# A change to a kernel

A Trainium2 kernel in Tile for eight cores. Each change is traced through the code before it is run; then its result is given, and at the end why.

## The inputs

From the reference program:

~~~python
kernel_name = 'mk_adaln_d1_jaxref_r4_70e246'
_drawn_inputs = setup_float32
def setup_float32(seed: int=0):
    np.random.seed(seed)
    _w = jnp.asarray
    def _L0_attn_setup():
        import jax, jax.numpy as jnp
        import numpy as np
        N_HEADS = 16
        D_MODEL = 256
        SEQ_LEN = 512
        BATCH = 4
        key = jax.random.key(0)
        k1, k2, k3 = jax.random.split(key, 3)
        std = 1.0 / np.sqrt(D_MODEL)
        x = jax.random.normal(k1, (BATCH, SEQ_LEN, D_MODEL), dtype=jnp.float32)
        w_qkv = std * jax.random.normal(k2, (D_MODEL, 3 * D_MODEL), dtype=jnp.float32)
        w_o = std * jax.random.normal(k3, (D_MODEL, D_MODEL), dtype=jnp.float32)
        return {'x': x, 'w_qkv': w_qkv, 'w_o': w_o}
    _L0_attn_in = _L0_attn_setup()
    def _L0_ffn_setup():
        import jax, jax.numpy as jnp
        import numpy as np
        N_EXPERTS = 8
        TOP_K = 2
        D_MODEL = 256
        HIDDEN = 1024
        ROUTED_H = 256
        BATCH, SEQ = (2, 1024)
        key = jax.random.key(0)
        ks = jax.random.split(key, 8)
        std = 0.02
        return {'x': jax.random.normal(ks[0], (BATCH, SEQ, D_MODEL), dtype=jnp.float32), 'w12': std * jax.random.normal(ks[1], (N_EXPERTS, 2 * ROUTED_H, D_MODEL), dtype=jnp.float32), 'w3': std * jax.random.normal(ks[2], (N_EXPERTS, D_MODEL, ROUTED_H), dtype=jnp.float32), 'shared_w1': std * jax.random.normal(ks[3], (HIDDEN, D_MODEL), dtype=jnp.float32), 'shared_w2': std * jax.random.normal(ks[4], (HIDDEN, D_MODEL), dtype=jnp.float32), 'shared_w3': std * jax.random.normal(ks[5], (D_MODEL, HIDDEN), dtype=jnp.float32), 'router_w': std * jax.random.normal(ks[6], (N_EXPERTS, D_MODEL), dtype=jnp.float32), 'expert_bias': jnp.zeros((N_EXPERTS,), dtype=jnp.float32)}
    _L0_ffn_in = _L0_ffn_setup()
    _L0_c = _w((lambda *s: np.random.randn(*s).astype(np.float32) * 0.05)(8, 256))
    _L0_wmod = _w((lambda *s: np.random.randn(*s).astype(np.float32) * 0.05)(256, 6 * 256) * 256 ** (-0.5))
    _d = {'L0_attn_x': _L0_attn_in['x'], 'L0_attn_w_qkv': _L0_attn_in['w_qkv'], 'L0_attn_w_o': _L0_attn_in['w_o'], 'L0_ffn_w12': _L0_ffn_in['w12'], 'L0_ffn_w3': _L0_ffn_in['w3'], 'L0_ffn_shared_w1': _L0_ffn_in['shared_w1'], 'L0_ffn_shared_w2': _L0_ffn_in['shared_w2'], 'L0_ffn_shared_w3': _L0_ffn_in['shared_w3'], 'L0_ffn_router_w': _L0_ffn_in['router_w'], 'L0_ffn_expert_bias': _L0_ffn_in['expert_bias'], 'L0_c': _L0_c, 'L0_wmod': _L0_wmod}
    _x0 = _d['L0_attn_x']
    _d['L0_attn_x'] = jax.random.normal(jax.random.fold_in(jax.random.key(0), 1), (8, 1024, 256), dtype=_x0.dtype)
    del _x0
    return _d
def setup_float32(seed=0):
    import zlib
    import numpy as np
    out = dict(_drawn_inputs(seed))
    spreads = {'L0_ffn_expert_bias': (0.0, 0.8)}
    factors = {'L0_ffn_w12': 8.0,
     'L0_ffn_w3': 8.0,
     'L0_ffn_shared_w1': 6.794,
     'L0_ffn_shared_w2': 6.728,
     'L0_ffn_shared_w3': 6.709,
     'L0_ffn_router_w': 8.0}
    for name, (base, spread) in spreads.items():
        noise = np.random.default_rng([zlib.crc32(name.encode()), seed]).standard_normal(out[name].shape)
        drawn = base * np.exp(spread * noise) if base else spread * noise
        out[name] = jnp.asarray(drawn.astype(out[name].dtype))
    for name, factor in factors.items():
        out[name] = (out[name] * factor).astype(out[name].dtype)
    return out
def setup_inputs():
    return {k: jnp.asarray(v).astype(jnp.bfloat16) for k, v in setup_float32(0).items()}
~~~

## The kernel

This version passes the check below.

~~~python
from concourse import mybir
import concourse.bass as bass
BF = mybir.dt.bfloat16
F32 = mybir.dt.float32
U32 = mybir.dt.uint32
ALU = mybir.AluOpType
AF = mybir.ActivationFunctionType
AX = mybir.AxisListType
CORES = ("core_a", "core_b", "hbm")
W = 2304
def input_shard_spec():
    return {
        "L0_attn_x": (CORES, None, None),
        "L0_c": (CORES, None),
        "L0_ffn_w12": (CORES, None, None),
        "L0_ffn_w3": (CORES, None, None),
        "L0_ffn_shared_w1": (CORES, None),
        "L0_ffn_shared_w2": (CORES, None),
        "L0_ffn_shared_w3": (None, CORES),
    }
def kernel(tc, ins, outs):
    nc = tc.nc
    out = outs[0]
    x_d = ins["L0_attn_x"]
    c_d = ins["L0_c"]
    wqkv_d, wo_d = ins["L0_attn_w_qkv"], ins["L0_attn_w_o"]
    w12_d, w3_d = ins["L0_ffn_w12"], ins["L0_ffn_w3"]
    s1_d, s2_d, s3_d = ins["L0_ffn_shared_w1"], ins["L0_ffn_shared_w2"], ins["L0_ffn_shared_w3"]
    rw_d, eb_d, wmod_d = ins["L0_ffn_router_w"], ins["L0_ffn_expert_bias"], ins["L0_wmod"]
    V, S, G, T = nc.vector, nc.scalar, nc.gpsimd, nc.tensor
    ALLC = [list(range(8))]
    with tc.sbuf_pool(name="const", bufs=1) as cp, tc.sbuf_pool(name="work", bufs=3) as wp, \
            tc.sbuf_pool(name="pt", bufs=5) as ptp, tc.sbuf_pool(name="hb", bufs=3) as hbp, \
            tc.tile_pool(name="dram", bufs=1, space=bass.MemoryType.DRAM) as dp, \
            tc.psum_pool(name="ps_sc", bufs=2) as ps_sc, tc.psum_pool(name="ps_o", bufs=1) as ps_o, \
            tc.psum_pool(name="ps_m", bufs=3) as ps_m, \
            tc.manual_schedule(engines={mybir.EngineType.PE, mybir.EngineType.Activation, mybir.EngineType.Pool, mybir.EngineType.DVE}):
        x_sb = cp.tile([128, 8, 256], BF, name="x_sb")
        xv = x_d[0, :, :].rearrange("(t p) d -> p t d", p=128)
        cT = cp.tile([128, 2], BF, name="cT")
        wmod = cp.tile([128, 2, 1536], BF, name="wmod")
        wmv = wmod_d[:, :].rearrange("(k p) n -> p k n", p=128)
        wqkv = cp.tile([128, 2, 16, 48], BF, name="wqkv")
        wn = cp.tile([128, 4, 256], BF, name="wn")
        wn3 = cp.tile([128, 2, 256], BF, name="wn3")
        ws1 = cp.tile([128, 256], BF, name="ws1")
        ws2 = cp.tile([128, 256], BF, name="ws2")
        ws3 = cp.tile([128, 2, 128], BF, name="ws3")
        rw = cp.tile([8, 256], BF, name="rw")
        eb = cp.tile([128, 8], BF, name="eb")
        wo = cp.tile([128, 2, 256], BF, name="wo")
        nc.sync.dma_start(out=x_sb[:, 0:2, :], in_=xv[:, 0:2, :])
        nc.scalar.dma_start(out=cT[:], in_=c_d[0, :].rearrange("(k p) -> p k", p=128))
        nc.sync.dma_start(out=x_sb[:, 2:8, :], in_=xv[:, 2:8, :])
        nc.scalar.dma_start(out=wmod[:, :, 0:512], in_=wmv[:, :, 0:512])
        nc.sync.dma_start(out=wqkv[:], in_=wqkv_d[:, :].rearrange("(k p) (h c) -> p k h c", p=128, h=16))
        nc.sync.dma_start(out=wn[:], in_=w12_d[0, :, :].rearrange("(a p) d -> p a d", p=128))
        nc.sync.dma_start(out=wn3[:], in_=w3_d[0, :, :].rearrange("(a p) d -> p a d", p=128))
        nc.sync.dma_start(out=ws1[:], in_=s1_d[:, :])
        nc.sync.dma_start(out=ws2[:], in_=s2_d[:, :])
        nc.sync.dma_start(out=ws3[:], in_=s3_d[:, :].rearrange("(a p) h -> p a h", p=128))
        nc.sync.dma_start(out=wmod[:, :, 512:1536], in_=wmv[:, :, 512:1536])
        nc.sync.dma_start(out=wo[:], in_=wo_d[:, :].rearrange("(k p) n -> p k n", p=128))
        nc.sync.dma_start(out=rw[:], in_=rw_d[:, :])
        nc.sync.dma_start(out=eb[:], in_=eb_d[:].partition_broadcast(128))
        warm = cp.tile([128, 512], BF, name="warm")
        V.memset(warm[:], 0.0)
        neghalf = cp.tile([128, 2], F32, name="neghalf")
        G.memset(neghalf[:], -0.5)
        ident = cp.tile([128, 128], BF, name="ident")
        G.affine_select(out=ident[:], in_=warm[:, 0:128], pattern=[[-1, 128]], base=0, channel_multiplier=1,
                        compare_op=ALU.not_equal, fill=1.0)
        tload = cp.tile([128, 1], F32, name="tload")
        S.activation(tload[:], warm[:, 0:1], AF.Exp)
        z = cp.tile([128, 8, 256], BF, name="z")
        hT = cp.tile([128, 2, 1024], BF, name="hT", tag="hT")
        wqp = cp.tile([128, 2, 16, 32], BF, name="wqp")
        wkp = cp.tile([128, 2, 16, 32], BF, name="wkp")
        VO = cp.tile([128, 8, 16, 17], BF, name="VO")
        QT = cp.tile([128, 4, 1024], BF, name="QT", tag="QT")
        KT = cp.tile([128, 4, 1024], BF, name="KT")
        AT = cp.tile([128, 2, 1024], BF, name="AT")
        x1 = cp.tile([128, 8, 256], F32, name="x1")
        h2T = cp.tile([128, 2, 1024], BF, name="h2T")
        modc = cp.tile([128, 8], F32, name="modc")
        gabs = cp.tile([128, 512], F32, name="gabs")
        gbc = cp.tile([128, 512], BF, name="gbc")
        wsh = cp.tile([128, W], BF, name="wsh")
        wall = cp.tile([128, 8, W], BF, name="wall")
        gB = [cp.tile([128, 8, 256], BF, name=f"gB{i}") for i in range(2)]
        g_d = dp.tile([4, 8, 256], BF, name="g_d")
        identf = cp.tile([128, 128], F32, name="identf")
        iota8 = cp.tile([128, 2, 8], F32, name="iota8")
        pwm = ps_m.tile([128, 512], F32, name="pwm", tag="m")
        for _ in range(18):
            T.matmul(pwm[:], warm[:, 0:128], warm[:], start=True, stop=True)
        sF = cp.tile([128, 2], F32, name="sF")
        S.activation(sF[:], cT[:], AF.Exp, scale=-1.0)
        for k in range(2):
            S.copy(wqp[:, k, :, 0:16], wqkv[:, k, :, 0:16])
            S.mul(wqp[:, k, :, 16:32], wqkv[:, k, :, 0:16], -1.0)
            S.copy(wkp[:, k, :, 0:16], wqkv[:, k, :, 16:32])
            S.mul(wkp[:, k, :, 16:32], wqkv[:, k, :, 16:32], -1.0)
        V.tensor_scalar_add(sF[:], sF[:], 1.0)
        V.reciprocal(sF[:], sF[:])
        V.tensor_tensor(out=sF[:], in0=sF[:], in1=cT[:], op=ALU.mult)
        sT = cp.tile([128, 2, 2], BF, name="sT")
        V.tensor_copy(sT[:, 0, :], sF[:])
        V.tensor_tensor(out=sT[:, 1, :], in0=sF[:], in1=sT[:, 0, :], op=ALU.subtract)
        def mod_cols(cols, base):
            pm = ps_m.tile([128, 512], F32, name="pm", tag="m")
            for i, col in enumerate(cols):
                for k in range(2):
                    T.matmul(pm[:, i:i + 1], wmod[:, k, col:col + 128], sT[:, 0, k:k + 1], start=(k == 0), stop=(k == 1))
            V.tensor_copy(modc[:, base:base + 2], pm[:, 0:2])
            V.tensor_scalar_add(modc[:, base + 2:base + 4], pm[:, 2:4], 1.0)
        def ln_stats(src, tp):
            mv = wp.tile([128, 2, 2], F32, name="mv", bufs=4)
            for u in range(2):
                st = wp.tile([128, 6], F32, name="st")
                V.bn_stats(out=st[:], in_=src[:, 2 * tp + u, :])
                V.bn_aggr(out=mv[:, u, :], in_=st[:])
            rs = wp.tile([128, 2], F32, name="rs", bufs=4)
            G.tensor_scalar(out=rs[:], in0=mv[:, :, 1], scalar1=1e-5, scalar2=None, op0=ALU.add)
            G.tensor_tensor(out=rs[:], in0=rs[:], in1=neghalf[:], op=ALU.pow)
            return mv, rs
        lns = {}
        def ln1(tp):
            mv, rs = lns[tp]
            for u in range(2):
                t = 2 * tp + u
                V.tensor_scalar(out=z[:, t, :], in0=x_sb[:, t, :], scalar1=mv[:, u, 0:1], scalar2=rs[:, u:u + 1],
                                op0=ALU.subtract, op1=ALU.mult)
        def proj(b, first):
            ts = slice(256 * b, 256 * b + 256)
            pt = ps_m.tile([128, 2, 256], BF, name="pt", tag="m")
            for u in range(2):
                for k in range(2):
                    T.transpose(pt[:, k, 128 * u:128 * u + 128], z[:, 2 * b + u, 128 * k:128 * k + 128], ident[:])
            for k in range(2):
                V.tensor_scalar(out=hT[:, k, ts], in0=pt[:, k, :], scalar1=modc[:, 2 + k:3 + k],
                                scalar2=modc[:, k:k + 1], op0=ALU.mult, op1=ALU.add)
            yield 330, 1000
            for g in range(4):
                pq = ps_m.tile([128, 2, 256], F32, name="pq", tag="m")
                for i, wsrc in enumerate((wqp, wkp)):
                    for k in range(2):
                        T.matmul(pq[:, i, :], wsrc[:, k, 4 * g:4 * g + 4, :].rearrange("p h c -> p (h c)"),
                                 hT[:, k, ts], start=(k == 0), stop=(k == 1))
                V.tensor_copy(QT[:, g, ts], pq[:, 0, :])
                if b < 2:
                    S.copy(KT[:, g, ts], pq[:, 1, :])
                else:
                    V.tensor_copy(KT[:, g, ts], pq[:, 1, :])
                yield 525, 0
                if g == 0:
                    pv = ps_m.tile([128, 2, 16, 16], F32, name="pv", tag="m")
                    for u in range(2):
                        t = 2 * b + u
                        for k in range(2):
                            T.matmul(pv[:, u], hT[:, k, 128 * t:128 * t + 128], wqkv[:, k, :, 32:48],
                                     start=(k == 0), stop=(k == 1))
                    V.tensor_copy(VO[:, 2 * b:2 * b + 2, :, 0:16].rearrange("p t h c -> p (t h) c"),
                                  pv[:].rearrange("p t h c -> p (t h) c"))
                    yield 525, 0
        lns[0] = ln_stats(x_sb, 0)
        lns[1] = ln_stats(x_sb, 1)
        mod_cols([0, 128, 256, 384], 0)
        ln1(0)
        pj = proj(0, True)
        next(pj)
        lns[2] = ln_stats(x_sb, 2)
        next(pj)
        G.memset(VO[:, :, :, 16:17], 1.0)
        ln1(1)
        next(pj)
        G.tensor_copy(identf[:], ident[:])
        for e in range(8):
            G.memset(iota8[:, :, e:e + 1], float(e))
        def weights():
            blocks = []
            for k in range(2):
                for a in range(4):
                    blocks.append((wn[:, a, 128 * k:128 * k + 128], 512 * k + 128 * a))
            for hc in range(2):
                for a in range(2):
                    blocks.append((wn3[:, a, 128 * hc:128 * hc + 128], 1024 + 256 * hc + 128 * a))
            for k in range(2):
                blocks.append((ws1[:, 128 * k:128 * k + 128], 1536 + 128 * k))
            for k in range(2):
                blocks.append((ws2[:, 128 * k:128 * k + 128], 1792 + 128 * k))
            for a in range(2):
                blocks.append((ws3[:, a, :], 2048 + 128 * a))
            for q in range(0, 18, 4):
                nb = min(4, 18 - q)
                pw = ps_m.tile([128, 512], BF, name="pwt", tag="m")
                for i in range(nb):
                    T.transpose(pw[:, 128 * i:128 * i + 128], blocks[q + i][0], ident[:])
                c0 = blocks[q][1]
                if q % 8:
                    V.tensor_copy(wsh[:, c0:c0 + 128 * nb], pw[:, 0:128 * nb])
                else:
                    S.copy(wsh[:, c0:c0 + 128 * nb], pw[:, 0:128 * nb])
                yield 330, 0
            with tc.collective(replica_groups=ALLC, shared_outs=[wall[:]], sems=1) as cc:
                cc.remote_dma_broadcast_einops(wall[:], wsh[:], remote_sem=cc.sems[0], repeat="R p f -> S p R f")
                cc.wait_inc(cc.sems[0], 16, acquire=[wall[:]])
        gb2 = cp.tile([128, 256], BF, name="gb2")
        rwT = cp.tile([128, 2, 8], BF, name="rwT")
        def gating():
            mod_cols([768, 896, 1024, 1152], 4)
            sB = cp.tile([128, 2, 2, 128], BF, name="sB")
            V.tensor_copy(sB[:].rearrange("p a k n -> p (a k) n"),
                          sT[:].rearrange("p a (k o) -> p (a k) o", o=1).to_broadcast([128, 4, 128]))
            yield 250, 600
            pg = ps_m.tile([128, 512], F32, name="pg", tag="m")
            for i, col in enumerate([512, 1280]):
                for q in range(4):
                    T.matmul(pg[:, 256 * i:256 * i + 256], sB[:, q // 2, q % 2, :], wmod[:, q % 2, col:col + 256],
                             start=(q == 0), stop=(q == 3))
            sg = cp.tile([128, 512], F32, name="sg")
            V.tensor_scalar(out=sg[:], in0=pg[:], scalar1=0.0, scalar2=2.0, op0=ALU.is_ge, op1=ALU.mult)
            S.activation(gabs[:], pg[:], AF.Abs)
            yield 1300, 0
            V.tensor_scalar_max(gabs[:], gabs[:], 0.25)
            V.scalar_tensor_tensor(out=gbc[:], in0=sg[:], scalar=-1.0, in1=gabs[:], op0=ALU.add, op1=ALU.mult)
            V.tensor_tensor(out=wo[:], in0=wo[:], in1=gbc[:, None, 0:256].to_broadcast([128, 2, 256]), op=ALU.mult)
            V.tensor_scalar_mul(gb2[:], gbc[:, 256:512], 0.5)
            yield 0, 0
            pr = ps_m.tile([128, 2, 8], BF, name="pr", tag="m")
            for k in range(2):
                T.transpose(pr[:, k, :], rw[:, 128 * k:128 * k + 128], ident[0:8, 0:8])
            V.tensor_copy(rwT[:], pr[:])
            yield 100, 0
        def fold():
            for r in range(8):
                G.tensor_tensor(out=wall[:, r, 2048:2304], in0=wall[:, r, 2048:2304], in1=gb2[:], op=ALU.mult)
                yield
            for r in range(8):
                for i in range(2):
                    c0 = 1024 + 256 * i
                    G.tensor_tensor(out=wall[:, r, c0:c0 + 256], in0=wall[:, r, c0:c0 + 256], in1=gb2[:], op=ALU.mult)
                    yield
        steps = [(b, g, ktp, jp) for b in range(4) for g in range(4) for ktp in range(b + 1) for jp in range(2)]
        tiles, po, ats = {}, {}, {}
        def qk(s):
            b, g, ktp, jp = s
            diag = ktp == b
            sc = ps_sc.tile([128, 2, 512], F32, name="sc", tag="sc")
            for kk in range(2):
                kt = 2 * ktp + kk
                q0 = 256 * b + (128 if diag and kk else 0)
                n = 256 * b + 256 - q0
                for jj in range(2):
                    j = 2 * jp + jj
                    T.matmul(sc[:, jj, 256 * kk:256 * kk + n], KT[32 * j:32 * j + 32, g, 128 * kt:128 * kt + 128],
                             QT[32 * j:32 * j + 32, g, q0:q0 + n], start=True, stop=True)
            ncol = 384 if diag else 512
            p = ptp.tile([128, 2, 512], BF, name="ptile", tag="pt")
            S.activation(p[:, :, 0:ncol], sc[:, :, 0:ncol], AF.Exp, scale=1.0 / 32.0)
            if diag:
                pd = p[:].rearrange("p j (a c) -> p j a c", c=256)[:, :, :, 0:128]
                G.affine_select(out=pd, in_=pd, pattern=[[0, 2], [0, 2], [1, 128]],
                                base=0, channel_multiplier=-1, compare_op=ALU.is_ge, fill=0.0)
            tiles[s] = p
        def pv(s):
            b, g, ktp, jp = s
            diag = ktp == b
            first = ktp == 0 and jp == 0
            if first:
                po[b, g] = ps_o.tile([128, 2, 4, 17], F32, name="po", tag="o")
                if g == 0:
                    ats[b] = wp.tile([128, 2, 256], BF, name="at")
            o, p = po[b, g], tiles.pop(s)
            for kk in range(2):
                kt = 2 * ktp + kk
                for jj in range(2):
                    j = 2 * jp + jj
                    for u in range(2):
                        if diag and kk and u == 0:
                            continue
                        c0 = 256 * kk + (128 * u if not (diag and kk) else 0)
                        T.matmul(o[:, u, j, :], p[:, jj, c0:c0 + 128], VO[:, kt, 4 * g + j, :],
                                 start=first, stop=(kt == 2 * b + u), skip_group_check=True)
                        first = False
            if ktp == b and jp == 1:
                at = ats[b]
                rc = wp.tile([128, 2, 4], F32, name="rc")
                V.reciprocal(rc[:], o[:, :, :, 16])
                V.tensor_tensor(out=at[:, :, 64 * g:64 * g + 64].rearrange("p u (j d) -> p u j d", j=4),
                                in0=o[:, :, :, 0:16],
                                in1=rc[:].rearrange("p u (j o) -> p u j o", o=1).to_broadcast([128, 2, 4, 16]),
                                op=ALU.mult)
        def post(b):
            at = ats[b]
            cs = slice(256 * b, 256 * b + 256)
            yield 0, 900
            pa = ps_m.tile([128, 2, 256], BF, name="pa", tag="m")
            for u in range(2):
                for k in range(2):
                    T.transpose(pa[:, k, 128 * u:128 * u + 128], at[:, u, 128 * k:128 * k + 128], ident[:])
            V.tensor_copy(AT[:, :, cs], pa[:])
            yield 330, 1000
            pw = ps_m.tile([128, 2, 256], F32, name="pw", tag="m")
            for u in range(2):
                t = 2 * b + u
                for k in range(2):
                    T.matmul(pw[:, u, :], AT[:, k, 128 * t:128 * t + 128], wo[:, k, :], start=(k == 0), stop=(k == 1))
            V.tensor_tensor(out=x1[:, 2 * b:2 * b + 2, :], in0=pw[:], in1=x_sb[:, 2 * b:2 * b + 2, :], op=ALU.add)
            mv, rs = ln_stats(x1, b)
            yield 650, 3300
            zf = wp.tile([128, 2, 256], F32, name="zf", bufs=2)
            for u in range(2):
                V.tensor_scalar(out=zf[:, u, :], in0=x1[:, 2 * b + u, :], scalar1=mv[:, u, 0:1], scalar2=rs[:, u:u + 1],
                                op0=ALU.subtract, op1=ALU.mult)
            yield 0, 700
            pt = ps_m.tile([128, 2, 256], F32, name="ptf", tag="m")
            for u in range(2):
                for k in range(2):
                    T.transpose(pt[:, k, 128 * u:128 * u + 128], zf[:, u, 128 * k:128 * k + 128], identf[:])
            h2f = wp.tile([128, 2, 256], F32, name="h2f", bufs=2)
            h2l = wp.tile([128, 2, 256], BF, name="h2l", bufs=2)
            for k in range(2):
                V.tensor_scalar(out=h2f[:, k, :], in0=pt[:, k, :], scalar1=modc[:, 6 + k:7 + k],
                                scalar2=modc[:, 4 + k:5 + k], op0=ALU.mult, op1=ALU.add)
            V.tensor_copy(h2T[:, :, cs], h2f[:])
            G.tensor_tensor(out=h2l[:], in0=h2f[:], in1=h2T[:, :, cs], op=ALU.subtract)
            bulk.append(ffn(b, 0))
            yield 660, 3000
            pl = ps_m.tile([128, 2, 8], F32, name="pl", tag="m")
            for u in range(2):
                for q in range(4):
                    src = h2T[:, q % 2, 256 * b + 128 * u:256 * b + 128 * u + 128] if q < 2 else h2l[:, q % 2, 128 * u:128 * u + 128]
                    T.matmul(pl[:, u, :], src, rwT[:, q % 2, :], start=(q == 0), stop=(q == 3))
            sc8 = wp.tile([128, 2, 8], F32, name="sc8")
            S.activation(sc8[:], pl[:], AF.Tanh, scale=0.5)
            yield 270, 600
            V.tensor_scalar(out=sc8[:], in0=sc8[:], scalar1=0.5, scalar2=0.5, op0=ALU.mult, op1=ALU.add)
            bi = wp.tile([128, 2, 8], F32, name="bi")
            V.tensor_tensor(out=bi[:], in0=sc8[:], in1=eb[:, None, :].to_broadcast([128, 2, 8]), op=ALU.add)
            mx = wp.tile([128, 2, 8], F32, name="mx")
            ix = wp.tile([128, 2, 8], U32, name="ix")
            for u in range(2):
                V.max_with_indices(out_max=mx[:, u, :], out_indices=ix[:, u, :], in_=bi[:, u, :])
            ixf = wp.tile([128, 2, 2], F32, name="ixf")
            V.tensor_copy(ixf[:], ix[:, :, 0:2])
            m0 = wp.tile([128, 2, 8], F32, name="m0")
            m1 = wp.tile([128, 2, 8], F32, name="m1")
            V.tensor_tensor(out=m0[:], in0=iota8[:], in1=ixf[:, :, 0:1].to_broadcast([128, 2, 8]), op=ALU.is_equal)
            V.tensor_tensor(out=m1[:], in0=iota8[:], in1=ixf[:, :, 1:2].to_broadcast([128, 2, 8]), op=ALU.is_equal)
            V.tensor_tensor(out=m0[:], in0=m0[:], in1=m1[:], op=ALU.add)
            ga = wp.tile([128, 2, 8], BF, name="ga")
            V.tensor_tensor(out=ga[:], in0=m0[:], in1=sc8[:], op=ALU.mult)
            yield 0, 2200
            pgt = ps_m.tile([8, 256], BF, name="pgt", tag="m")
            for u in range(2):
                T.transpose(pgt[:, 128 * u:128 * u + 128], ga[:, u, :], ident[:])
            gT = wp.tile([8, 256], BF, name="gT")
            V.tensor_copy(gT[:], pgt[:])
            if b < 3:
                nc.sync.dma_start(out=g_d[b, :, :], in_=gT[:])
                nc.sync.dma_start(out=gB[b % 2][:], in_=g_d[b, :, :].partition_broadcast(128))
                yield 100, 5000
            else:
                yield 100, 400
                for e in range(0, 8, 2):
                    pgb = ps_m.tile([128, 2, 256], F32, name="pgb", tag="m")
                    for i in range(2):
                        T.matmul(pgb[:, i, :], ident[0:8, e + i:e + i + 1].to_broadcast([8, 128]), gT[:], start=True, stop=True)
                    S.copy(gB[b % 2][:, e:e + 2, :], pgb[:])
                    yield 270, 0
            bulk.append(ffn(b, 1))
            bulk.append(ffn(b, 2))
        mine = cp.tile([128, 8, 256], BF, name="mine")
        every = cp.tile([128, 4, 8, 512], BF, name="every")
        xgs = {}
        def send(py, b, u0, u1):
            ts = slice(2 * b + u0, 2 * b + u1)
            cs = slice(256 * u0, 256 * u1)
            V.tensor_tensor(out=mine[:, ts, :], in0=py[:, u0:u1, :], in1=x1[:, ts, :], op=ALU.add)
            with tc.collective(replica_groups=ALLC, shared_outs=[every[:, b, :, cs]], sems=1) as cc:
                cc.remote_dma_broadcast_einops(every[:, b, :, cs], mine[:, ts, :].rearrange("p t d -> p (t d)"),
                                               remote_sem=cc.sems[0], repeat="R p f -> S p R f")
                cc.wait_inc(cc.sems[0], 16, acquire=[every[:, b, :, cs]])
            for r in range(8):
                nc.sync.dma_start(out=out[r, 256 * b + 128 * u0:256 * b + 128 * u1, :].rearrange("(t p) d -> p t d", p=128),
                                  in_=every[:, b, r, cs].rearrange("p (t d) -> p t d", t=u1 - u0))
        def ffn(b, kind):
            cs = slice(256 * b, 256 * b + 256)
            hh = hbp.tile([128, 8, 256], BF, name="hh8", bufs=2)
            def gated(r):
                xg = hbp.tile([128, 2, 256], BF, name="xg", bufs=4)
                G.tensor_tensor(out=xg[:], in0=h2T[:, :, cs], in1=gB[b % 2][:, None, r, :].to_broadcast([128, 2, 256]),
                                op=ALU.mult)
                xgs[b, r] = xg
            if kind == 1:
                gated(0)
                gated(1)
            def cols_of(n):
                if kind:
                    r, i = 4 * (kind - 1) + n // 2, n % 2
                    if i == 0 and r + 2 < 8:
                        gated(r + 2)
                    return r, [[512 * k + 256 * h + 128 * i for k in range(2)] for h in range(2)], xgs[b, r]
                return n, [[1536 + 256 * h + 128 * k for k in range(2)] for h in range(2)], h2T[:, :, cs]
            def first_layer(ph, n):
                r, cols, second = cols_of(n)
                for h in range(2):
                    for k in range(2):
                        T.matmul(ph[:, h, :], wall[:, r, cols[h][k]:cols[h][k] + 128], h2T[:, k, cs] if h == 0 else second[:, k, :],
                                 start=(k == 0), stop=(k == 1))
            n = 0
            while n < 8:
                if st["tail"] and n % 2 == 0:
                    ph = ps_sc.tile([128, 2, 2, 256], F32, name="ph2", tag="sc")
                    first_layer(ph[:, 0], n)
                    first_layer(ph[:, 1], n + 1)
                    sl = hbp.tile([128, 2, 256], BF, name="sl", bufs=2)
                    S.activation(sl[:], ph[:, :, 0, :], AF.Silu)
                    V.scalar_tensor_tensor(out=hh[:, n:n + 2, :], in0=sl[:], scalar=2.0, in1=ph[:, :, 1, :], op0=ALU.mult, op1=ALU.mult)
                    n += 2
                    yield 1050, 0
                    continue
                ph = ps_m.tile([128, 2, 256], F32, name="ph", tag="m")
                first_layer(ph, n)
                th = hbp.tile([128, 256], BF, name="th")
                S.activation(th[:], ph[:, 0, :], AF.Tanh, scale=0.5)
                uu = hbp.tile([128, 256], BF, name="uu")
                V.scalar_tensor_tensor(out=uu[:], in0=th[:], scalar=1.0, in1=ph[:, 0, :], op0=ALU.add, op1=ALU.mult)
                V.tensor_tensor(out=hh[:, n, :], in0=uu[:], in1=ph[:, 1, :], op=ALU.mult)
                n += 1
                yield 525, 0
            def out_part():
                py = ps_m.tile([128, 2, 256], F32, name="py", tag="m")
                for u in range(2):
                    if u and kind == 2 and b == 3:
                        py = ps_m.tile([128, 2, 256], F32, name="py", tag="m")
                    out_u(py, u)
                    yield 1050, 0
                ts = slice(2 * b, 2 * b + 2)
                if kind < 2:
                    V.tensor_tensor(out=x1[:, ts, :], in0=py[:], in1=x1[:, ts, :], op=ALU.add)
                elif b < 3:
                    send(py, b, 0, 2)
            def out_u(py, u):
                for n in range(8):
                    w = wall[:, n, 2048:2304]
                    if kind:
                        r, i = 4 * (kind - 1) + n // 2, n % 2
                        w = wall[:, r, 1024 + 256 * i:1280 + 256 * i]
                    T.matmul(py[:, u, :], hh[:, n, 128 * u:128 * u + 128], w, start=(n == 0), stop=(n == 7))
                if kind == 2 and b == 3:
                    send(py, b, u, u + 1)
            outq.append([2, out_part()])
        from collections import deque
        chain, bulk, poolq, outq = deque(), deque(), deque(), deque()
        st = dict(tail=False, now=0.0, acc=0.0, ready=0.0)
        def step_chain():
            try:
                cost, delay = next(chain[0])
            except StopIteration:
                chain.popleft()
                cost, delay = 0, 0
            st["now"] += cost
            st["acc"] -= cost
            st["ready"] = st["now"] + delay
        def step_bulk():
            q = bulk
            if outq and (outq[0][0] <= 0 or not bulk):
                q = outq
            try:
                cost, _ = next(q[0] if q is bulk else q[0][1])
                if q is bulk and outq:
                    outq[0][0] -= 1
            except StopIteration:
                q.popleft()
                cost = 0
            st["now"] += cost
            st["acc"] -= cost
        def fill(budget):
            st["acc"] += budget
            while st["acc"] > 0:
                if chain and st["ready"] <= st["now"]:
                    step_chain()
                elif bulk or outq:
                    step_bulk()
                else:
                    st["now"] += st["acc"]
                    st["acc"] = 0.0
        def finish(gen, q, step):
            while gen in q:
                step()
        wgen = weights()
        for _ in wgen:
            pass
        gens = {b: proj(b, False) for b in range(1, 4)}
        for _ in pj:
            pass
        def ln_rest():
            ln1(2)
            lns[3] = ln_stats(x_sb, 3)
            yield 0, 1300
            ln1(3)
        chain.append(gens[1])
        chain.append(gating())
        chain.append(ln_rest())
        n = len(steps)
        qk(steps[0])
        qk(steps[1])
        for i in range(n):
            b = steps[i][0]
            if i + 2 < n:
                b2 = steps[i + 2][0]
                if b2 != steps[i + 1][0]:
                    finish(gens[b2], chain, step_chain)
                qk(steps[i + 2])
            if i >= 1:
                pv(steps[i - 1])
                if steps[i][0] != steps[i - 1][0]:
                    pb = steps[i - 1][0]
                    if pb == 0:
                        poolq.append(fold())
                    chain.append(post(pb))
                    if pb + 2 < 4:
                        chain.append(gens[pb + 2])
            if poolq:
                try:
                    next(poolq[0])
                except StopIteration:
                    poolq.popleft()
            st["now"] += 600
            fill((1300, 1050, 850, 420)[b])
        pv(steps[n - 1])
        chain.append(post(3))
        st["tail"] = True
        while chain or bulk or outq:
            if chain and (st["ready"] <= st["now"] or not (bulk or outq)):
                step_chain()
            else:
                step_bulk()
~~~

## The check

Each version is built for the chip and then run in the instruction-level simulator with its race detector on. The run must end, and the outputs must be finite and agree with the reference within bounds. A version can fail by a data race, a semaphore race, a deadlock, NaN or inf, wrong values, a read of memory that it has not written, or a refusal by the build. The simulator fills memory that was never written with NaN and refuses most reads of bytes that still belong to an earlier tile. Tile gives a tile its slot at its first write; tiles of one tag take their slots in the order in which the code first writes them, while other ready work may be reordered; a deadlock over slots is found when the kernel is built. The race detector takes semaphore waits and drains, with what follows from them, as order. Queue order serves between TensorE's matmuls and transposes, except in the row-tile case below; on another engine it does not order a compute instruction's write after an earlier compute instruction's read, whatever the distance. It also counts as data races, when nothing orders them, two engines on one PSUM bank and 32-partition quadrant, reads included; two matmuls from different row tiles of one tiling mode into one bank and quadrant; and two Pool instructions in which different Q7 cores both read or both write the same 16 partitions, the cores being counted from each operand's start partition. A wait on an engine's compute instruction covers its earlier compute instructions. Most reads of SBUF or PSUM bytes last written under another tensor's name are refused, padding included.

## Change 1, to the kernel above

~~~diff
--- before.py
+++ after.py
@@ -125,6 +125,7 @@
             G.tensor_tensor(out=rs[:], in0=rs[:], in1=neghalf[:], op=ALU.pow)
             return mv, rs
         lns = {}
+        mqk = cp.tile([128, 2, 4, 4], F32, name="mqk")
         def ln1(tp):
             mv, rs = lns[tp]
             for u in range(2):
@@ -138,8 +139,11 @@
                 for k in range(2):
                     T.transpose(pt[:, k, 128 * u:128 * u + 128], z[:, 2 * b + u, 128 * k:128 * k + 128], ident[:])
             for k in range(2):
-                V.tensor_scalar(out=hT[:, k, ts], in0=pt[:, k, :], scalar1=modc[:, 2 + k:3 + k],
-                                scalar2=modc[:, k:k + 1], op0=ALU.mult, op1=ALU.add)
+                if first:
+                    V.tensor_scalar(out=hT[:, k, ts], in0=pt[:, k, :], scalar1=modc[:, 2 + k:3 + k],
+                                    scalar2=modc[:, k:k + 1], op0=ALU.mult, op1=ALU.add)
+                else:
+                    S.activation(hT[:, k, ts], pt[:, k, :], AF.Identity, scale=modc[:, 2 + k:3 + k], bias=modc[:, k:k + 1])
             yield 330, 1000
             for g in range(4):
                 pq = ps_m.tile([128, 2, 256], F32, name="pq", tag="m")
@@ -147,11 +151,9 @@
                     for k in range(2):
                         T.matmul(pq[:, i, :], wsrc[:, k, 4 * g:4 * g + 4, :].rearrange("p h c -> p (h c)"),
                                  hT[:, k, ts], start=(k == 0), stop=(k == 1))
-                V.tensor_copy(QT[:, g, ts], pq[:, 0, :])
-                if b < 2:
-                    S.copy(KT[:, g, ts], pq[:, 1, :])
-                else:
-                    V.tensor_copy(KT[:, g, ts], pq[:, 1, :])
+                for i, dst in enumerate((QT, KT)):
+                    V.tensor_scalar(out=dst[:, g, ts], in0=pq[:, i, :], scalar1=1.0, scalar2=None, op0=ALU.mult, op1=ALU.max,
+                                    accum_out=mqk[:, i, g, b:b + 1])
                 yield 525, 0
                 if g == 0:
                     pv = ps_m.tile([128, 2, 16, 16], F32, name="pv", tag="m")
@@ -160,8 +162,8 @@
                         for k in range(2):
                             T.matmul(pv[:, u], hT[:, k, 128 * t:128 * t + 128], wqkv[:, k, :, 32:48],
                                      start=(k == 0), stop=(k == 1))
-                    V.tensor_copy(VO[:, 2 * b:2 * b + 2, :, 0:16].rearrange("p t h c -> p (t h) c"),
-                                  pv[:].rearrange("p t h c -> p (t h) c"))
+                    S.copy(VO[:, 2 * b:2 * b + 2, :, 0:16].rearrange("p t h c -> p (t h) c"),
+                           pv[:].rearrange("p t h c -> p (t h) c"))
                     yield 525, 0
         lns[0] = ln_stats(x_sb, 0)
         lns[1] = ln_stats(x_sb, 1)
@@ -231,6 +233,7 @@
             for k in range(2):
                 T.transpose(pr[:, k, :], rw[:, 128 * k:128 * k + 128], ident[0:8, 0:8])
             V.tensor_copy(rwT[:], pr[:])
+            poolq.append(fold())
             yield 100, 0
         def fold():
             for r in range(8):
@@ -269,7 +272,7 @@
             first = ktp == 0 and jp == 0
             if first:
                 po[b, g] = ps_o.tile([128, 2, 4, 17], F32, name="po", tag="o")
-                if g == 0:
+                if g == 0 and b not in ats:
                     ats[b] = wp.tile([128, 2, 256], BF, name="at")
             o, p = po[b, g], tiles.pop(s)
             for kk in range(2):
@@ -502,35 +505,84 @@
             yield 0, 1300
             ln1(3)
         chain.append(gens[1])
+        chain.append(ln_rest())
+        chain.append(gens[2])
+        chain.append(gens[3])
+        def need_max():
+            mr = cp.tile([128, 8], F32, name="mr")
+            V.tensor_reduce(out=mr[:], in_=mqk[:].rearrange("p i g b -> p (i g) b"), axis=AX.X, op=ALU.max)
+            pm = ps_m.tile([128, 512], F32, name="pmx", tag="m")
+            pn = ps_m.tile([128, 512], F32, name="pnx", tag="m")
+            for i, p in enumerate((pm, pn)):
+                for g in range(4):
+                    T.matmul(p[0:1, 128 * g:128 * g + 128], mr[:, 4 * i + g:4 * i + g + 1], identf[:], start=True, stop=True)
+            hm = cp.tile([1, 2, 16], F32, name="hm")
+            for i, p in enumerate((pm, pn)):
+                V.tensor_reduce(out=hm[:, i, :], in_=p[0:1, :].rearrange("p (h c) -> p h c", c=32), axis=AX.X, op=ALU.max)
+            V.tensor_tensor(out=hm[:, 0, :], in0=hm[:, 0, :], in1=hm[:, 1, :], op=ALU.mult)
+            fl = cp.tile([1, 2], F32, name="fl")
+            V.tensor_reduce(out=fl[:, 0:1], in_=hm[:, 0, :], axis=AX.X, op=ALU.max)
+            fi = cp.tile([1, 1], mybir.dt.int32, name="fi")
+            V.tensor_scalar(out=fi[:], in0=fl[:, 0:1], scalar1=60.0, scalar2=None, op0=ALU.is_ge)
+            return nc.values_load(fi[0:1, 0:1], min_val=0, max_val=1)
+        def shift_by_max():
+            msk, mrow = x1[:, 0, 0:128], x1[:, 1, 0:128].rearrange("p (t h) -> p t h", h=16)
+            nm, mT, ones = AT[:, 0, 0:128].rearrange("p (t h) -> p t h", h=16), h2T[0:16, 0, :], h2T[0:1, 1, :]
+            G.memset(msk, 0.0)
+            G.affine_select(out=msk, in_=msk, pattern=[[-1, 128]], base=0, channel_multiplier=1, compare_op=ALU.is_ge, fill=-1e30)
+            G.memset(ones, 1.0)
+            for t in range(8):
+                nk = 128 * t + 128
+                for h in range(16):
+                    g, j = h // 4, h % 4
+                    sc = ps_sc.tile([128, 1024], F32, name="scm", tag="sc")
+                    for k0 in range(0, nk, 512):
+                        k1 = min(nk, k0 + 512)
+                        T.matmul(sc[:, k0:k1], QT[32 * j:32 * j + 32, g, 128 * t:128 * t + 128], KT[32 * j:32 * j + 32, g, k0:k1],
+                                 start=True, stop=True)
+                    V.tensor_tensor(out=sc[:, nk - 128:nk], in0=sc[:, nk - 128:nk], in1=msk, op=ALU.add)
+                    V.tensor_reduce(out=mrow[:, t, h:h + 1], in_=sc[:, 0:nk], axis=AX.X, op=ALU.max)
+            V.tensor_scalar_mul(nm, mrow, -1.0)
+            for t in range(8):
+                pmt = ps_m.tile([16, 128], BF, name="pmt", tag="m")
+                T.transpose(pmt[:], nm[:, t, :], ident[:])
+                V.tensor_copy(mT[:, 128 * t:128 * t + 128], pmt[:])
+            for j in range(4):
+                V.tensor_scalar_mul(QT[32 * j:32 * j + 1, :, :], QT[32 * j:32 * j + 1, :, :], 2.0)
+                for g in range(4):
+                    nc.sync.dma_start(out=QT[32 * j + 16:32 * j + 17, g, :], in_=mT[4 * g + j:4 * g + j + 1, :])
+                    nc.sync.dma_start(out=KT[32 * j + 16:32 * j + 17, g, :], in_=ones)
+            for s in steps[:8]:
+                qk(s)
+                pv(s)
+        def attend(lo, hi):
+            qk(steps[lo])
+            qk(steps[lo + 1])
+            for i in range(lo, hi):
+                b = steps[i][0]
+                if i + 2 < hi:
+                    qk(steps[i + 2])
+                if i > lo:
+                    pv(steps[i - 1])
+                    if b != steps[i - 1][0]:
+                        chain.append(post(b - 1))
+                if poolq:
+                    try:
+                        next(poolq[0])
+                    except StopIteration:
+                        poolq.popleft()
+                st["now"] += 600
+                fill((1300, 1050, 850, 420)[b])
+            pv(steps[hi - 1])
+        n = len(steps)
+        attend(0, 8)
+        finish(gens[3], chain, step_chain)
+        flag = need_max()
+        with tc.If(flag != 0, preferred_fallthrough_block=False):
+            shift_by_max()
         chain.append(gating())
-        chain.append(ln_rest())
-        n = len(steps)
-        qk(steps[0])
-        qk(steps[1])
-        for i in range(n):
-            b = steps[i][0]
-            if i + 2 < n:
-                b2 = steps[i + 2][0]
-                if b2 != steps[i + 1][0]:
-                    finish(gens[b2], chain, step_chain)
-                qk(steps[i + 2])
-            if i >= 1:
-                pv(steps[i - 1])
-                if steps[i][0] != steps[i - 1][0]:
-                    pb = steps[i - 1][0]
-                    if pb == 0:
-                        poolq.append(fold())
-                    chain.append(post(pb))
-                    if pb + 2 < 4:
-                        chain.append(gens[pb + 2])
-            if poolq:
-                try:
-                    next(poolq[0])
-                except StopIteration:
-                    poolq.popleft()
-            st["now"] += 600
-            fill((1300, 1050, 850, 420)[b])
-        pv(steps[n - 1])
+        chain.append(post(0))
+        attend(8, n)
         chain.append(post(3))
         st["tail"] = True
         while chain or bulk or outq:
~~~

### Trace

1. Hunks in order.
 - `mqk` [128,2,4,4] F32 is added, 128 B per partition.
 - `proj`: hT for b≥1 is now written by ScalarE `Identity` with pointer scale and bias.
 - QT and KT are both written by VectorE `tensor_scalar` with `accum_out=mqk[:, i, g, b:b+1]`.
 - The VO copy moves to ScalarE.
 - `fold()` is queued from `gating()`.
 - `ats[b]` is kept when it already exists.
 - The tail holds `need_max`, `shift_by_max` under `tc.If`, and `attend(0,8)` / `attend(8,n)`; gating now runs after the If.

2. Operand legality in `proj`. `S.activation(hT[:, k, ts], pt[:, k, :], AF.Identity, scale=modc[...], bias=modc[...])` reads a bf16 PSUM transpose and writes SBUF; both pointers are fp32 [128,1]. The Trainium skill (ScalarE: Activation LUTs) gives out = func(scale*in + bias), the same affine as before. `modc` columns 0..3 were written by `mod_cols(..., 0)` before any proj. Legal, same value.

3. `accum_out` form: in*1.0 goes to bf16 QT, and op1=max reduces along 256 columns into an fp32 word. PSUM supplies the one tensor input. The PSUM page names `tensor_scalar` with an accumulator output as an existing form. Each mqk word [i,g,b] is written once: b=0 by `pj`, b=1..3 by `gens`. The stored QT/KT values are unchanged.

4. Are all producers traced before their readers? `chain` starts as gens[1], ln_rest, gens[2], gens[3]. gens[1] reads z tiles 2,3, done by `ln1(1)`; ln_rest writes tiles 4..7 before gens[2] and gens[3]. `attend(0,8)` covers the eight b=0 steps (4 g, one ktp, 2 jp), needing QT, KT and VO for b=0, all from the drained `pj` except VO's column 16, which `G.memset` wrote before. Then `finish(gens[3], ...)` drains the rest, so all 32 mqk columns exist when `need_max` reads them, and later b find all of QT/KT/VO.

5. `need_max`. `pmx` and `pnx` take two of the three "m" slots, with nothing else pending there. Each matmul is mr column [128,1] against identf [128,128], giving [1,128] at 128g; four fill a 2 KiB bank row. `start=True` four times in one bank clears bits, not data, and no group is open, so earlier columns survive (the Trainium skill, PSUM). Reads are limited to `p[0:1, :]`, all 512 written. `hm`, `fl[:,0:1]` and `fi` are written before being read; `fl` column 1 is never read. identf was written by `G.tensor_copy` earlier.

6. Is the branch taken? Rows hold q and -q, so the group max is max|q|. LayerNormed x with w of std 1/16 gives q and k near unit spread; the largest of about 16 thousand is 4 to 5, so the product is about 20 to 25, below 60. `fi` is 0 and the block is skipped. Its scratch regions x1, AT and h2T are wholly rewritten by `post` before being read, so skipping leaves no unwritten read.

7. Does the branch body build? `scm` [128,1024] F32 is two banks, the size of the "sc" slot; each matmul covers at most 512 columns. `pmt` [16,128] BF fits a bank. Row writes use partitions 32j and DMA handles 32j+16. `qk(s)`/`pv(s)` consume their tiles inside the block, and `b not in ats` keeps the original `at` object. How the builder counts semaphores for a skipped block is not printed.

8. Is fold traced before its readers? This order now depends on the budget model. After `attend(0,8)`: now=15200, acc=0, gens[3] with five 525 steps left; finish leaves now=17825, acc=-2625. At i=8 and 9 acc is -1575, -525: nothing runs. i=10: gating first part. i=11: second. i=12: the remaining parts, fold queued with `gb2` already written, and post(0) begins.

9. fold r=0 for columns 2048:2304 is then issued at i=13, r=7 at i=20. post(0): pa at i=13, pw at 14, zf at 17, ptf at 18, where ffn(0,0) joins bulk. Its eight 525 steps: one at 18, two at 19, two at 20, two at 21, the last at 22. `out_part` first reads `wall[:, n, 2048:2304]` at i=22, two trips after r=7. Closed, with small slack.

10. Columns 1024..1535 are folded at i=21+2r+i', so r=3 ends at 28 and r=7 at 36. post(0) runs s8 at i=23 with delay 5000; ffn(0,1) joins bulk at i=28. Eight steps at 850 per trip put its output matmuls at i≥32, and ffn(0,2)'s another five or more trips later with out work between, past 36. No unscaled read.

11. gating precedes post(0) in the FIFO `chain`, so `wo`, `modc[:, 4:8]` and `rwT` are ready before pw, ptf and pl. In `attend(8, n)`, post(0) is appended once by hand and `post(b - 1)` at i=24 and i=48; post(3) follows.

12. Reuse of `gB[b % 2]`: post(2) writes gB[0], which ffn(0,1) and ffn(0,2) read. From i=28 to 48 the supply is about 17000, against about 12600 of ffn(0,*) with outs plus about 2000 of post(1); the reads are traced before post(2) starts. post(3) reaches gB[1] only after over 11000 units of delay in the tail, during which bulk drains, and ffn(1,2) needs its gates only in its first steps. Both orders hold.

13. Slots: "at" has three; the fourth, for b=3, comes after post(0) read ats[0] at i=13. "mv" and "rs" have four: lns 0..3 are consumed before post. Inputs of each ps_m tile are read before the yield. Space grows by a few hundred bytes. The removed ScalarE KT copy only moves to VectorE; Tile draws the waits.

14. PSUM bank conflicts: pt, pq and pv are separate bank tiles, each written by PE and read by one engine afterwards, with Tile tracking the dependency. In the accumulator pair pq, both halves are read by VectorE alone.

15. Weighing: no fault was found. The riskiest new access is `out_part` reading the folded columns, closed by `poolq.append(fold())` in gating ahead of post(0) and the two-trip margin of step 9. Remaining doubt lies in the builder's handling of `tc.If` with manual scheduling and of `accum_out` with max. The forecast is a pass.

Verdict before the run: it passes the check (chance of passing: 77 in 100).

### Result

The version passed the check.

## Why change 1 passed

A near version read memory that it had not written, or went out of bounds:

~~~text
concourse.bass_interp.WorkerFailure: Worker process crashed during simulation: 1 (exit code 1), 3 (exit code 1), 5 (exit code 1), 6 (exit code 1)
Worker 1 raised RuntimeError: Attempt to read data for sbuf tensor gb2_286 (id: 56) accessed memory that's uninitialized
(The other workers' errors are in this exception's `raised`, and on stderr.)
~~~

From that version to this one:

~~~diff
--- before.py
+++ after.py
@@ -234,4 +234,5 @@
                 T.transpose(pr[:, k, :], rw[:, 128 * k:128 * k + 128], ident[0:8, 0:8])
             V.tensor_copy(rwT[:], pr[:])
+            poolq.append(fold())
             yield 100, 0
         def fold():
@@ -581,5 +582,4 @@
             shift_by_max()
         chain.append(gating())
-        poolq.append(fold())
         chain.append(post(0))
         attend(8, n)
~~~

The weak place is the order in which the code writes two things: `V.tensor_scalar_mul(gb2[:], gbc[:, 256:512], 0.5)` in the third part of `gating()`, and the first `fold()` instruction, which reads `gb2[:]`. Tile draws a wait only from a writer already in the code, so a read placed first has none (the tile-tracking rule).

`attend` polls `poolq` once per trip, before `fill`. After `attend(0, 8)` and `finish(gens[3], ...)`, `st["acc"]` is -2625. At budget 1050 the gating parts therefore run at i=10, i=11 and i=12, and `gb2` is written in the `fill` of i=12.

The near version queued `fold()` just before `attend(8, n)`. Polls at i=8 to i=12 would then place five reads, r=0 to 4, ahead of that write. The message, "sbuf tensor gb2_286 ... uninitialized", names that tensor; the reader is likely the r=0 multiply, though the message gives no instruction.

Queuing `fold()` in the fourth part of `gating()`, after the write, puts the first poll after the write whatever the budgets do; with these budgets it is i=13. Readers still come later: r=7 of columns 2048:2304 is placed at i=20, and `out_part` first reads them at i=22.

In the original kernel `gating()` stood second in `chain`; by the same budget arithmetic it wrote `gb2` at i=5, before `fold()` was queued at i=8.

On a chip. No chip run of this version is shown, and a pass in the simulator leaves that open.

The trace in hindsight. The forecast was right. Step 8 decided it: "fold queued with `gb2` already written" is the exact condition the near version lacked, and its counts of 15200, 17825 and -2625 recompute. Step 9's slack also holds: r=7 at i=20, first reader at i=22. Step 15 credited the right line but named `out_part`'s read of folded columns as the riskiest; the near run shows the `gb2` read was the one that broke.

One sentence of step 13 is too wide: except for `kind == 2 and b == 3`, `py` in `out_part` is held across yields and read only after them, as it was before the change. The step's conclusion stands.

Step 6 rested on an estimate that the flag stays 0; no run prints the flag, so the body of `shift_by_max` may be not run. The pass settles that the builder accepts `tc.If` here and `accum_out` with max.

To carry over. When a generator is queued to be polled from a loop, trace at which trip its first instruction is written and check that the generator producing its operand has already passed the writing line; queuing the consumer from inside the producer, after the write, settles it independently of the budgets.
